# A change to a kernel

A Trainium2 kernel in raw Bass. Each change is traced through the code before it is run; then its result is given, and at the end why.

## The inputs

From the reference program:

~~~python
kernel_name = 'mk_conv_preact_d2_conv_nhwc512_r2_5e03ec'
_drawn_inputs = setup_inputs
def setup_inputs(seed: int=0):
    np.random.seed(seed)
    _w = jnp.asarray
    def _rec_inputs():
        import jax
        import jax.numpy as jnp
        _gk = jax.random.key(seed)
        x = -0.0003929 + 0.9999 * jax.random.normal(jax.random.fold_in(_gk, 1), (8, 32, 32, 256), jnp.float32)
        return x
    x = _rec_inputs()
    def _L0_conv_setup():
        import jax, jax.numpy as jnp
        import numpy as np
        DIM = 256
        NUM_HEADS = 8
        B, NW, W = (8, 32, 32)
        key = jax.random.key(seed)
        k1, k2, k3 = jax.random.split(key, 3)
        x = jax.random.normal(k1, (B, NW, W, DIM), dtype=jnp.float32)
        w_qkv = jax.random.normal(k2, (DIM, 3 * DIM), dtype=jnp.float32) * DIM ** (-0.5)
        w_proj = jax.random.normal(k3, (DIM, DIM), dtype=jnp.float32) * DIM ** (-0.5)
        b_proj = jnp.zeros((DIM,), dtype=jnp.float32)
        return {'x': x, 'w_qkv': w_qkv, 'w_proj': w_proj, 'b_proj': b_proj}
    _L0_conv_all = _L0_conv_setup()
    _L0_conv_in = {k: v for k, v in _L0_conv_all.items() if k in ('w_qkv', 'w_proj', 'b_proj')}
    del _L0_conv_all
    def _L1_conv_setup():
        import jax, jax.numpy as jnp
        import numpy as np
        key = jax.random.key(seed)
        k1, k2, k3, k4, k5 = jax.random.split(key, 5)
        B, H, W, C = (4, 32, 32, 256)
        ratio = 8
        d = C // ratio
        x = jax.random.normal(k1, (B, H, W, C), dtype=jnp.float32)
        Wq = jax.random.normal(k2, (C, d), dtype=jnp.float32) * np.sqrt(2.0 / C)
        Wk = jax.random.normal(k3, (C, d), dtype=jnp.float32) * np.sqrt(2.0 / C)
        Wv = jax.random.normal(k4, (C, C), dtype=jnp.float32) * np.sqrt(2.0 / C)
        gamma = jax.random.normal(k5, (1,), dtype=jnp.float32)
        return {'x': x, 'Wq': Wq, 'Wk': Wk, 'Wv': Wv, 'gamma': gamma}
    _L1_conv_all = _L1_conv_setup()
    _L1_conv_in = {k: v for k, v in _L1_conv_all.items() if k in ('Wq', 'Wk', 'Wv', 'gamma')}
    del _L1_conv_all
    return {'x': x, 'L0_conv_w_qkv': _L0_conv_in['w_qkv'], 'L0_conv_w_proj': _L0_conv_in['w_proj'], 'L0_conv_b_proj': _L0_conv_in['b_proj'], 'L1_conv_Wq': _L1_conv_in['Wq'], 'L1_conv_Wk': _L1_conv_in['Wk'], 'L1_conv_Wv': _L1_conv_in['Wv'], 'L1_conv_gamma': _L1_conv_in['gamma']}
def setup_inputs(seed=0):
    import zlib
    import numpy as np
    out = dict(_drawn_inputs(seed))
    spreads = {'L0_conv_b_proj': (0.0, 0.1)}
    factors = {}
    for name, (base, spread) in spreads.items():
        noise = np.random.default_rng([zlib.crc32(name.encode()), seed]).standard_normal(out[name].shape)
        drawn = base * np.exp(spread * noise) if base else spread * noise
        out[name] = jnp.asarray(drawn.astype(out[name].dtype))
    for name, factor in factors.items():
        out[name] = (out[name] * factor).astype(out[name].dtype)
    return out
~~~

## The kernel

This version passes the check below. Parts that the changes do not touch are left out, as marked.

~~~python
import concourse.bass as bass
from concourse import mybir
from contextlib import ExitStack
F32 = mybir.dt.float32
F16 = mybir.dt.float16
ALU = mybir.AluOpType
ACT = mybir.ActivationFunctionType
X = mybir.AxisListType.X
P = 128
IMAGES, TOKENS, CH = 8, 1024, 256
TILES = TOKENS // P
CT = CH // P
CHUNK = 512
CHUNKS = TOKENS // CHUNK
TPC = CHUNK // P
HEADS, DH = 8, 32
WIN = 32
GROUP = 8
DVE_HIGH = (1, 3, 4)
VCOL = CH + 2
EPS = 1e-5
ROW_SCALE = 2.0 ** 15
def nth(b, per, n):
    return b * per + n
def build(nc, x, w_qkv, w_proj, b_proj, wq1, wk1, wv1, gamma, ident_d, group_d, masks_d, out):
    x_v = x.rearrange("b (t y) w c -> b t (y w) c", t=TILES)
    out_v = out.rearrange("b (t y) w c -> b t (y w) c", t=TILES)
    with ExitStack() as ctx:
        def sb(name, shape, dt=F32):
            return ctx.enter_context(nc.sbuf_tensor(name, shape, dt))
        def sem(name):
            return ctx.enter_context(nc.semaphore(name))
# ... lines 33 to 92 left out
        pa = ctx.enter_context(nc.psum_tensor("pa", [P, 4, CHUNK], F32))
        pb = ctx.enter_context(nc.psum_tensor("pb", [P, 4, CHUNK], F32))
# ... lines 95 to 123 left out
        a_oh = sem("a_oh")
        a_ol = sem("a_ol")
        a_ox = sem("a_ox")
        b_copy = sem("b_copy")
        b_qk = sem("b_qk")
        b_qkh = sem("b_qkh")
        b_qkl = sem("b_qkl")
        b_stack = sem("b_stack")
        b_v = sem("b_v")
        b_vh = sem("b_vh")
        b_vl = sem("b_vl")
        b_s = sem("b_s")
        b_max = sem("b_max")
# ... lines 137 to 146 left out
        b_yfac = sem("b_yfac")
        b_y = sem("b_y")
        b_out = [sem(f"b_out{j}") for j in range(4)]
        n_ = {k: {e: sem(f"{k}n_{e}") for e in (
# ... lines 151 to 161 left out
            "r",
            "nb",
            "xn",
            "nh",
            "nl",
        )} for k in "ab"}
        bufs = {"a": dict(src=xin, xT=a_xT, xn=xn32, nh=a_nh, nl=a_nl, ps=pa, col=384, **norm["a"], **{"s_" + k: v for k, v in n_["a"].items()}),
                "b": dict(src=x1, xT=b_xT, xn=xn32, nh=b_nh, nl=b_nl, ps=pb, col=0, **norm["b"], **{"s_" + k: v for k, v in n_["b"].items()})}
        def after(eng, s, value):
            if not (isinstance(value, int) and value <= 0):
                eng.wait_ge(s, value)
        def all_steps(eng, first, second):
            def peeled(half, i):
                half(i, *(0 <= n < IMAGES for n in (i, i - 1, i + 1, i + 2)))
            for i in range(-1, 2):
                peeled(first, i)
                peeled(second, i)
            with eng.Fori(2, IMAGES - 3) as i:
                first(i, True, True, True, True)
                second(i, True, True, True, True)
            for i in range(IMAGES - 3, IMAGES + 1):
                peeled(first, i)
                peeled(second, i)
        def split3(out_ap, lhs, rhs, start=True, stop=True):
            (lh, ll), (rh, rl) = lhs, rhs
            nc.tensor.matmul(out_ap, lh, rh, start=start, stop=False)
            nc.tensor.matmul(out_ap, lh, rl, start=False, stop=False)
            return nc.tensor.matmul(out_ap, ll, rh, start=False, stop=stop)
        def last_image(b):
            return isinstance(b, int) and b == IMAGES - 1
        def result_bank(b, it):
            if last_image(b):
                it = it % 6
                return pa[:, it, :] if it < 4 else pb[:, it - 2, :]
            return pb[:, 2 + it % 2, :]
        def out_banks(g):
            return pa[:].rearrange("p w (t g su i) -> p g (w t) su i", t=TILES, g=2, i=4)[:, g]
        def out_parts(part, g):
            return o_src[:].rearrange("p s u l g (n i) -> p l g n (s u) i", i=4)[:, part, g]
        def store_pair(eng, b, j):
            dst = out_v[b] if isinstance(b, int) else out_v[bass.ds(b, 1)].rearrange("o t p c -> (o t) p c")
            eng.wait_ge(b_y, nth(b, 8, 2 * j + 2))
            eng.nop(nofuse=True)
            eng.dma_start(dst[2 * j:2 * j + 2].rearrange("t p c -> p t c"), y[:, 2 * j:2 * j + 2, :]).then_inc(b_out[j], 16)
        block = ctx.enter_context(nc.Block())
        @block.sync
        def _(sp):
            sp.dma_start(ident[:], ident_d).then_inc(s_const, 16)
            def load(b):
                for c in range(CHUNKS):
                    after(sp, n_["a"]["tr"], nth(b, 4, 0))
                    sp.nop(nofuse=True)
                    after(sp, a_xb, nth(b, 1, 0))
                    sp.nop(nofuse=True)
                    src = x_v[b] if isinstance(b, int) else x_v[bass.ds(b, 1)].rearrange("o t p c -> (o t) p c")
                    sp.dma_start(xin[:, c * TPC:(c + 1) * TPC, :],
                                 src[c * TPC:(c + 1) * TPC].rearrange("t p c -> p t c")).then_inc(a_load[c], 16)
            def b_stacks(b):
                sp.wait_ge(b_qkl, nth(b, 2, 2))
                sp.nop(nofuse=True)
                after(sp, b_st, nth(b, 8, 0))
                sp.nop(nofuse=True)
                sp.dma_start(q_stack[0:64, :], qk_hl[0:64, :]).then_inc(b_stack, 16)
                sp.dma_start(k_stack[32:96, :], qk_hl[64:128, :]).then_inc(b_stack, 16)
                sp.dma_start(q_stack[64:96, :], qk_hl[0:32, :]).then_inc(b_stack, 16)
                sp.dma_start(k_stack[0:32, :], qk_hl[64:96, :]).then_inc(b_stack, 16)
            def a_regroup(b):
                sp.wait_ge(a_ol, nth(b, 2, 2))
                sp.nop(nofuse=True)
                after(sp, a_y, nth(b, 4, 0))
                sp.nop(nofuse=True)
                for r in range(4):
                    for s in range(4):
                        sp.dma_start(o_dst[32 * s:32 * s + 32, r], o_src[32 * r:32 * r + 32, s]).then_inc(a_ox, 16)
            def first(i, b, o, m, f):
                for j in range(3):
                    if o: store_pair(sp, i - 1, j)
            def second(i, b, o, m, f):
                if m: a_regroup(i + 1)
                if f and not (isinstance(i, int) and i + 3 >= IMAGES): load(i + 3)
                if m: b_stacks(i + 1)
            sp.dma_start(wp_f, w_proj.rearrange("(a p) n -> p a n", p=P)).then_inc(s_wp, 16)
            for n, w in enumerate((wq1, wq1, wk1, wk1)):
                sp.dma_start(wqk1_f[:, :, n * 32:(n + 1) * 32], w.rearrange("(a p) n -> p a n", p=P)).then_inc(s_wqk1, 16)
            load(0)
            second(-2, False, False, False, True)
            all_steps(sp, first, second)
            for j in range(4):
                sp.wait_ge(b_out[j], nth(IMAGES, 16, 0))
        @block.tensor
        def _(pe):
            def transposes(k, b, jobs):
                u = bufs[k]
                for j in jobs:
                    c, ct = divmod(j, CT)
                    if k == "a":
                        bank = j
                        pe.wait_ge(a_load[c], nth(b, 16, 16))
                        after(pe, a_sub, nth(b, 2, 0))
                    else:
                        bank = 2 + j % 2
                        pe.wait_ge(a_x1, nth(b, 4, 2 * (c + 1)))
                        if j < 2:
                            after(pe, b_vl, nth(b, 4, j - 1))
                        else:
                            pe.wait_ge(u["s_xt"], nth(b, 4, j - 1))
                    for t in range(TPC):
                        last = nc.tensor.transpose(u["ps"][:, bank, t * P:(t + 1) * P],
                                                   u["src"][:, c * TPC + t, ct * P:(ct + 1) * P], ident[:])
                    last.then_inc(u["s_tr"], 1)
            def group_mean(k, b):
                u = bufs[k]
                pe.wait_ge(u["s_mv"], nth(b, 2, 2))
                if k == "a":
                    after(pe, b_qkl, nth(b, 2, -2))
                nc.tensor.matmul(pb[:, 2, u["col"]:u["col"] + CT], group_avg[:], u["mv"][:, :, 0], start=True, stop=True).then_inc(u["s_gm"], 1)
            def group_var(k, b):
                u = bufs[k]
                pe.wait_ge(u["s_var"], nth(b, 1, 1))
                nc.tensor.matmul(pb[:, 3, u["col"]:u["col"] + CT], group_avg[:], u["e"][:], start=True, stop=True).then_inc(u["s_gv"], 1)
            def project_T(out_ap, wh, wl, cols, c, nh, nl):
                tok = slice(c * CHUNK, (c + 1) * CHUNK)
                for ct in range(CT):
                    last = split3(out_ap, (wh[:, ct, cols], wl[:, ct, cols]), (nh[:, ct, tok], nl[:, ct, tok]),
                                  start=(ct == 0), stop=(ct == CT - 1))
                return last
            def project(out_ap, lhs, wh, wl, cols):
                for ct in range(CT):
                    last = split3(out_ap, (lhs[0][:, ct], lhs[1][:, ct]), (wh[:, ct, cols], wl[:, ct, cols]),
                                  start=(ct == 0), stop=(ct == CT - 1))
                return last
            def a_project_qk(b, c, ds):
                for d in ds:
                    pe.wait_ge(n_["a"]["nl"], nth(b, 4, 2 * c + 2))
                    if c == 0:
                        after(pe, a_ol, nth(b, 2, 0))
                    elif d < 2:
                        pe.wait_ge(a_qe, nth(b, 4, d + 1))
                    elif isinstance(b, int) and b == 0:
                        pe.wait_ge(a_ke, nth(b, 4, d - 1))
                    else:
                        pe.wait_ge(a_x1, nth(b, 4, d - 3))
                    project_T(pa[:, d, :], wqkv_h, wqkv_l, slice(d * P, (d + 1) * P), c, a_nh, a_nl).then_inc(a_qk, 1)
            def a_project_v(b, js):
                for j in js:
                    if j < 2:
                        after(pe, b_exp, nth(b, 8, -8))
                    else:
                        pe.wait_ge(a_ve, nth(b, 4, j - 1))
                    for t in range(2):
                        tok = slice((2 * j + t) * P, (2 * j + t + 1) * P)
                        last = project(pb[:, j % 2, t * CH:(t + 1) * CH], (a_nh[:, :, tok], a_nl[:, :, tok]),
                                       wqkv_h, wqkv_l, slice(2 * CH, 3 * CH))
                    last.then_inc(a_v, 1)
            def a_scores(b, ts):
                if ts[0] == 0:
                    pe.wait_ge(a_qe, nth(b, 4, 4))
                    pe.wait_ge(a_ke, nth(b, 4, 4))
                    pe.nop(nofuse=True)
                if ts[0] == TPC:
                    pe.wait_ge(a_sub, nth(b, 2, 1))
                    pe.nop(nofuse=True)
                for t in ts:
                    for g in range(2):
                        for w in range(4):
                            n = t * 4 + w
                            tok = slice(n * WIN, (n + 1) * WIN)
                            for r in range(4):
                                rows = slice(32 * r, 32 * r + 32)
                                col = (2 * (t % TPC) + g) * WIN
                                last = nc.tensor.matmul(pa[32 * w:32 * w + 32, r, col:col + WIN],
                                                        qkT[rows, g, tok], qkT[rows, 2 + g, tok], start=True, stop=True)
                if ts[-1] % TPC == TPC - 1:
                    last.then_inc(a_s, 1)
            def a_output(b, b_next, ts):
                if ts[0] == 0:
                    pe.wait_ge(a_pt, nth(b, 2, 2))
                    pe.nop(nofuse=True)
                    if b_next:
                        pe.wait_ge(n_["a"]["xt"], nth(b, 4, 8))
                        pe.nop(nofuse=True)
                for t in ts:
                    for g in range(2):
                        for r in range(4):
                            h = 4 * g + r
                            blk = (r * 8 + 2 * (t % TPC) + g) * WIN
                            for w in range(4):
                                rows = slice(32 * w, 32 * w + 32)
                                col = (2 * t + g) * WIN
                                last = nc.tensor.matmul(pa[32 * r:32 * r + 32, w, col:col + WIN], v_tok[rows, t, h * DH:(h + 1) * DH],
                                                        pT[rows, t // TPC, blk:blk + WIN], start=True, stop=True)
                if ts[-1] == TILES - 1:
                    last.then_inc(a_o, 1)
            def a_projection(b, b_next, js):
                for j in js:
                    pe.wait_ge(a_ox, nth(b, 256, 256))
                    if j >= 2:
                        pe.wait_ge(a_x1, nth(b, 4, j - 1))
                    elif b_next:
                        pe.wait_ge(a_ke, nth(b, 4, j + 5))
                    for t in range(2):
                        h = 2 * j + t
                        lhs = [o_dst[:, h % 4, :, part, h // 4, :] for part in (0, 1)]
                        last = project(pa[:, 2 + j % 2, t * CH:(t + 1) * CH], lhs, wp_h, wp_l, slice(0, CH))
                    last.then_inc(a_y, 1)
            def b_project_qk(b, c):
                pe.wait_ge(n_["b"]["nl"], nth(b, 4, 2 * c + 2))
                project_T(pb[:, 2 + c, :], wqk1_h, wqk1_l, slice(0, P), c, b_nh, b_nl).then_inc(b_qk, 1)
            def b_project_v(b, f, js):
                for j in js:
                    if f and j == 0:
                        pe.wait_ge(n_["a"]["ve"], nth(b, 1, 3))
                    if j < 2:
                        after(pe, b_y, nth(b, 8, j - 1))
                    else:
                        pe.wait_ge(b_vl, nth(b, 4, j - 1))
                    for t in range(2):
                        tok = slice((2 * j + t) * P, (2 * j + t + 1) * P)
                        last = project(pb[:, 2 + j % 2, t * CH:(t + 1) * CH], (b_nh[:, :, tok], b_nl[:, :, tok]), wv1_h, wv1_l, slice(0, CH))
                    last.then_inc(b_v, 1)
            def b_energy(b, it, b_next):
                pe.wait_ge(b_stack, nth(b, 64, 64))
                if it == 0 and b_next:
                    pe.wait_ge(a_ve, nth(b, 4, 8))
                elif it == 0:
                    after(pe, b_exp, nth(b, 8, 0))
                else:
                    pe.wait_ge(b_max, nth(b, 8, it))
                for c in range(CHUNKS):
                    last = nc.tensor.matmul(pb[:, c, :], k_stack[0:96, it * P:(it + 1) * P],
                                            q_stack[0:96, c * CHUNK:(c + 1) * CHUNK], start=True, stop=True)
                last.then_inc(b_s, 1)
            def b_max_rows(b):
                pe.wait_ge(b_dup, nth(b, 1, 1))
                for it in range(TILES):
                    last = nc.tensor.matmul(pb[96:98, it // TPC, (it % TPC) * P:(it % TPC + 1) * P],
                                            max_dup[:, it, :], ident[:], start=True, stop=True)
                last.then_inc(b_row, 1)
            def b_energy_T(b, jt):
                if jt == 0:
                    pe.wait_ge(b_rowl, nth(b, 1, 1))
                else:
                    pe.wait_ge(b_exp, nth(b, 8, jt))
                for c in range(CHUNKS):
                    last = nc.tensor.matmul(pb[:, c, :], q_stack[0:98, jt * P:(jt + 1) * P],
                                            k_stack[0:98, c * CHUNK:(c + 1) * CHUNK], start=True, stop=True)
                last.then_inc(b_st, 1)
            def b_output(b, it, b_next, jts=range(TILES)):
                if last_image(b):
                    pe.wait_ge(b_el, nth(b, 8, jts[-1] + 1))
                    if it >= 6:
                        pe.wait_ge(b_y, nth(b, 8, it - 5))
                elif jts[0] == 0:
                    pe.wait_ge(b_el, nth(b, 8, 8))
                    if it >= 2:
                        pe.wait_ge(b_y, nth(b, 8, it - 1))
                    elif b_next:
                        pe.wait_ge(b_qkl, nth(b, 2, 3 + it))
                    else:
                        pe.wait_ge(b_vl, nth(b, 4, 4))
                rows = slice(it * P, (it + 1) * P)
                for jt in jts:
                    last = split3(result_bank(b, it)[:, 0:CH + 1], (e_h[:, jt, rows], e_l[:, jt, rows]),
                                  (v_h[:, jt, 0:CH + 1], v_l[:, jt, 0:CH + 1]), start=(jt == 0), stop=(jt == TILES - 1))
                if jts[-1] == TILES - 1:
                    last.then_inc(b_pv, 1)
            def first(i, b, o, m, f):
                for it in range(4):
                    if o and not last_image(i - 1): b_output(i - 1, it, b, range(0, 4))
                    if m and it < 2: a_scores(i + 1, (2 * it + 4,))
                    if b and it == 1: b_energy(i, 0, m)
                    if f and it == 3: transposes("a", i + 2, range(4))
                    if o and not last_image(i - 1): b_output(i - 1, it, b, range(4, 8))
                    if b and it >= 1: b_energy(i, it, m)
                    if m and it < 2: a_scores(i + 1, (2 * it + 5,))
                for it in range(4, 8):
                    if o and last_image(i - 1):
                        if it >= 6: b_output(i - 1, it, b)
                        continue
                    if o: b_output(i - 1, it, b, range(0, 4))
                    late = it == 4 and not f
                    if m and not late: a_output(i + 1, f, (2 * it - 8,))
                    if b and it == 7: b_energy(i, it, m)
                    if m and it == 7: a_output(i + 1, f, (7,))
                    if o: b_output(i - 1, it, b, range(4, 8))
                    if m and late: a_output(i + 1, f, (0,))
                    if m and it < 7: a_output(i + 1, f, (2 * it - 7,))
                    if b and it < 7: b_energy(i, it, m)
                    if f and it == 4: group_mean("a", i + 2)
                    if f and it == 5: group_var("a", i + 2)
            def outputs_behind(b, jts):
                for jt in jts:
                    if jt == 0:
                        pe.wait_ge(b_vl, nth(b, 4, 4))
                    for it in range(6):
                        b_output(b, it, False, (jt,))
            def second(i, b, o, m, f):
                if b: b_max_rows(i)
                if b: b_project_v(i, f, (0, 1))
                if b: b_energy_T(i, 0)
                if b: b_project_v(i, f, (2,))
                if f: a_project_qk(i + 2, 0, (0,))
                if b: b_energy_T(i, 1)
                if f: a_project_qk(i + 2, 0, (1,))
                if b and not f: b_project_v(i, f, (3,))
                if b: b_energy_T(i, 2)
                if f: a_project_qk(i + 2, 0, (2, 3))
                if b: b_energy_T(i, 3)
                if f: a_project_qk(i + 2, 1, (0,))
                if last_image(i): outputs_behind(i, (0,))
                if b: b_energy_T(i, 4)
                if b and f: b_project_v(i, f, (3,))
                if last_image(i): outputs_behind(i, (1,))
                if f: a_project_qk(i + 2, 1, (1,))
                if b: b_energy_T(i, 5)
                if last_image(i): outputs_behind(i, (2,))
                if m: a_projection(i + 1, f, (0, 1))
                if b: b_energy_T(i, 6)
                if last_image(i): outputs_behind(i, (3,))
                if m: a_projection(i + 1, f, (2,))
                if m: transposes("b", i + 1, (0, 1))
                if m: a_projection(i + 1, f, (3,))
                if b: b_energy_T(i, 7)
                if last_image(i): outputs_behind(i, range(4, 8))
                if f: a_project_qk(i + 2, 1, (2,))
                if f: a_project_qk(i + 2, 1, (3,))
                if m: transposes("b", i + 1, (2, 3))
                for j in range(4):
                    if f: a_scores(i + 2, (j,))
                    if m and j == 1: group_var("b", i + 1)
                    if f: a_project_v(i + 2, (j,))
                    if m and j == 0: group_mean("b", i + 1)
                for c in range(CHUNKS):
                    if m: b_project_qk(i + 1, c)
            pe.wait_ge(s_const, 80)
            pe.wait_ge(s_wmax, 1)
            nc.tensor.transpose(pb[0:5, 0, 0:P], wmax[:], ident[:]).then_inc(s_wmaxT, 1)
            pe.wait_ge(s_diag, 1)
            nc.tensor.matmul(pb[:, 1, 0:5], ones5[:], wmax_diag[:], start=True, stop=True).then_inc(s_unit_ps, 1)
            first(-2, False, False, False, True)
            pe.wait_ge(s_ready, 1)
            second(-2, False, False, False, True)
            pe.wait_ge(s_ready, 5)
            pe.wait_ge(s_pool, 5)
            all_steps(pe, first, second)
        @block.scalar
        def _(act):
            def copy_T(k, b, jobs):
                u = bufs[k]
                for j in jobs:
                    c, ct = divmod(j, CT)
                    act.wait_ge(u["s_tr"], nth(b, 4, j + 1))
                    nc.scalar.activation(u["xT"][:, ct, c * CHUNK:(c + 1) * CHUNK], u["ps"][:, j if k == "a" else 2 + j % 2, :], ACT.Copy).then_inc(u["s_xt"], 1)
            def normalise(k, b, last):
                u = bufs[k]
                act.wait_ge(u["s_nb"], nth(b, 1, 1))
                for c in range(CHUNKS):
                    for ct in range(CT):
                        j = c * CT + ct
                        if last is not None:
                            act.wait_ge(n_[last[0]]["nl"], nth(last[1], 4, j + 1))
                        if k == "a":
                            src = u["xT"][:, ct, :].rearrange("p (w t k) -> p t w k", w=4, k=WIN)[:, c * TPC:(c + 1) * TPC]
                            dst = u["xn"][:, j, :].rearrange("p (t w k) -> p t w k", w=4, k=WIN)
                        else:
                            src, dst = u["xT"][:, ct, c * CHUNK:(c + 1) * CHUNK], u["xn"][:, j, :]
                        nc.scalar.activation(dst, src, ACT.Identity,
                                             scale=u["r"][:, ct:ct + 1], bias=u["nb"][:, ct:ct + 1]).then_inc(u["s_xn"], 1)
            def a_copy_q(b, c):
                for d in range(2):
                    act.wait_ge(a_qk, nth(b, 8, 4 * c + d + 1))
                    after(act, a_s, nth(b, 2, 0))
                    for u in range(2):
                        last = nc.scalar.activation(
                            qkT[:, d, c * CHUNK:(c + 1) * CHUNK].rearrange("p (n s u i) -> p u n s i", s=4, u=2, i=4)[:, u],
                            pa[:, d, :].rearrange("p (n i u s) -> p u n s i", s=4, u=2, i=4)[:, u], ACT.Copy, scale=f_q[:, 0:1])
                    last.then_inc(a_qe, 1)
            def a_copy_v(b, js):
                for j in js:
                    act.wait_ge(a_v, nth(b, 4, j + 1))
                    after(act, a_o, nth(b, 1, 0))
                    nc.scalar.activation(v_tok[:, 2 * j:2 * j + 2, :].rearrange("p t n -> p (t n)"), pb[:, j % 2, :], ACT.Copy).then_inc(a_ve, 1)
            def a_exponential(b, c):
                act.wait_ge(a_sub, nth(b, 2, c + 1))
                nc.scalar.activation(s32[:, c, :], s32[:, c, :], ACT.Exp).then_inc(a_exp, 1)
            def a_out_high(b):
                act.wait_ge(a_o, nth(b, 1, 1))
                after(act, a_ox, nth(b, 256, 0))
                for g in range(2):
                    last = nc.scalar.activation(out_parts(0, g), out_banks(g), ACT.Copy)
                last.then_inc(a_oh, 1)
            def b_qk_high(b):
                for c in range(CHUNKS):
                    act.wait_ge(b_qk, nth(b, 2, c + 1))
                    nc.scalar.activation(qk_h[:, c * CHUNK:(c + 1) * CHUNK], pb[:, 2 + c, :], ACT.Copy).then_inc(b_qkh, 1)
            def b_v_high(b, js):
                for j in js:
                    act.wait_ge(b_v, nth(b, 4, j + 1))
                    after(act, b_pv, nth(b, 8, 0))
                    nc.scalar.activation(v_h[:, 2 * j:2 * j + 2, 0:CH], pb[:, 2 + j % 2, :].rearrange("p (t n) -> p t n", t=2), ACT.Copy).then_inc(b_vh, 1)
            def b_row_high(b):
                act.wait_ge(b_row, nth(b, 1, 1))
                nc.scalar.activation(max_row[96:98, :], pb[96:98, 0:2, :].rearrange("p a n -> p (a n)"), ACT.Copy).then_inc(b_rowh, 1)
            def b_exponential(b, jt):
                act.wait_ge(b_st, nth(b, 8, jt + 1))
                after(act, b_el, nth(b, 8, jt - 1))
                src = pb[:, 0:2, :].rearrange("p a n -> p (a n)")
                if jt not in DVE_HIGH:
                    nc.scalar.activation(e_h[:, jt, :], src, ACT.Exp, scale=f_energy[:, 0:1])
                nc.scalar.activation(e32[:, jt % 2, :], src, ACT.Exp, scale=f_energy[:, 0:1]).then_inc(b_exp, 1)
            def first(i, b, o, m, f):
                if m: a_exponential(i + 1, 1)
                if f: copy_T("a", i + 2, range(4))
                if f: normalise("a", i + 2, ("b", i) if b else ("a", i + 1) if m else None)
                if m: a_out_high(i + 1)
            def second(i, b, o, m, f):
                if b: b_row_high(i)
                if b: b_v_high(i, (0, 1))
                if b: b_exponential(i, 0)
                if o: store_pair(act, i - 1, 3)
                if b: b_exponential(i, 1)
                if b: b_v_high(i, (2,) if f else (2, 3))
                if b: b_exponential(i, 2)
                if f: a_copy_q(i + 2, 0)
                if b: b_exponential(i, 3)
                if b: b_exponential(i, 4)
                if b and f: b_v_high(i, (3,))
                if f: a_copy_q(i + 2, 1)
                for jt in range(5, 7):
                    if b: b_exponential(i, jt)
                if m: copy_T("b", i + 1, (0, 1))
                if b: b_exponential(i, 7)
                if m: copy_T("b", i + 1, (2, 3))
                if f: a_copy_v(i + 2, (0, 1))
                if m: normalise("b", i + 1, ("a", i + 2) if f else ("b", i))
                if f: a_copy_v(i + 2, (2, 3))
                if m: b_qk_high(i + 1)
                if f: a_exponential(i + 2, 0)
# ... lines 600 to 605 left out
            def weights_high(ns):
                for n in ns:
                    w, h, l, u = scaled[n]
                    nc.scalar.activation(h, w, ACT.Copy, scale=unit_inv[:, u:u + 1]).then_inc(s_high, 1)
# ... lines 610 to 616 left out
        def _(dve):
            def stats(k, b, chunks=range(CHUNKS)):
                u = bufs[k]
                for c in chunks:
                    for ct in range(CT):
                        dve.wait_ge(u["s_xt"], nth(b, 4, c * CT + ct + 1))
                        nc.vector.bn_stats(u["st"][:, ct, c, :], u["xT"][:, ct, c * CHUNK:(c + 1) * CHUNK]).then_inc(u["s_bn"], 1)
                if chunks[-1] != CHUNKS - 1:
                    return
                dve.wait_ge(u["s_bn"], nth(b, 4, 4))
                dve.nop(nofuse=True)
                for ct in range(CT):
                    nc.vector.bn_aggr(u["mv"][:, ct, :], u["st"][:, ct].rearrange("p c s -> p (c s)")).then_inc(u["s_mv"], 1)
            def group_mean(k, b):
                u = bufs[k]
                dve.wait_ge(u["s_gm"], nth(b, 1, 1))
                nc.vector.tensor_scalar(u["gm"][:], pb[:, 2, u["col"]:u["col"] + CT], -1.0, None, ALU.mult).then_inc(u["s_gmc"], 1)
                dve.wait_ge(u["s_gmc"], nth(b, 1, 1))
                nc.vector.tensor_tensor(u["d"][:], u["mv"][:, :, 0], u["gm"][:], ALU.add).then_inc(u["s_dev"], 1)
                dve.wait_ge(u["s_dev"], nth(b, 1, 1))
                nc.vector.tensor_tensor(u["e"][:], u["d"][:], u["d"][:], ALU.mult).then_inc(u["s_sq"], 1)
                dve.wait_ge(u["s_sq"], nth(b, 1, 1))
                nc.vector.tensor_tensor(u["e"][:], u["e"][:], u["mv"][:, :, 1], ALU.add).then_inc(u["s_var"], 1)
            def group_scale(k, b):
                u = bufs[k]
                dve.wait_ge(u["s_gv"], nth(b, 1, 1))
                nc.vector.tensor_scalar(u["ve"][:], pb[:, 3, u["col"]:u["col"] + CT], EPS, None, ALU.add).then_inc(u["s_ve"], 1)
            def norm_high(k, b):
                u = bufs[k]
                for c in range(CHUNKS):
                    for ct in range(CT):
                        j = c * CT + ct
                        dve.wait_ge(u["s_xn"], nth(b, 4, j + 1))
                        after(dve, a_v if k == "a" else b_v, nth(b, 4, 0))
                        nc.vector.tensor_copy(u["nh"][:, ct, c * CHUNK:(c + 1) * CHUNK], u["xn"][:, j, :]).then_inc(u["s_nh"], 1)
            def a_copy_k(b, c):
                for d in range(2, 4):
                    dve.wait_ge(a_qk, nth(b, 8, 4 * c + d + 1))
                    after(dve, a_s, nth(b, 2, 0))
                    nc.vector.tensor_copy(qkT[:, d, c * CHUNK:(c + 1) * CHUNK], pa[:, d, :]).then_inc(a_ke, 1)
            heads4 = dict(n=8, k=WIN)
            def a_maximum(b, c):
                dve.wait_ge(a_s, nth(b, 2, c + 1))
                s = pa[:, :, 0:CH].rearrange("p r (n k) -> p r n k", **heads4)
                m = a_rmax[:, c, :].rearrange("p (r n) -> p r n", r=4)
                nc.vector.tensor_reduce(m, s, X, ALU.max).then_inc(a_max, 1)
                dve.wait_ge(a_max, nth(b, 2, c + 1))
                nc.vector.tensor_tensor(s32[:, c, :].rearrange("p (r n k) -> p r n k", r=4, k=WIN), s,
                                        m.unsqueeze(3).broadcast_to([P, 4, 8, WIN]), ALU.subtract).then_inc(a_sub, 1)
            def a_row_sum(b, c):
                dve.wait_ge(a_exp, nth(b, 2, c + 1))
                nc.vector.tensor_reduce(a_rsum[:, c, :], s32[:, c, :].rearrange("p (n k) -> p n k", k=WIN), X, ALU.add).then_inc(a_sum, 1)
                dve.wait_ge(a_sum, nth(b, 2, c + 1))
                nc.vector.reciprocal(a_rinv[:, c, :], a_rsum[:, c, :]).then_inc(a_inv, 1)
            def a_transpose(b, c):
                dve.wait_ge(a_prob, nth(b, 2, c + 1))
                after(dve, a_o, nth(b, 1, 0))
                nc.vector.transpose(pT[:, c, :], s32[:, c, :]).then_inc(a_pt, 1)
            def a_out_low(b, g):
                dve.wait_ge(a_oh, nth(b, 1, 1))
                nc.vector.tensor_tensor(out_parts(1, g), out_banks(g), out_parts(0, g), ALU.subtract).then_inc(a_ol, 1)
            def a_residual(b, js):
                dve.wait_ge(a_xb, nth(b, 1, 1))
                after(dve, n_["b"]["tr"], nth(b, 4, 0))
                for j in js:
                    after(dve, b_copy, nth(b, 4, j - 3))
                    dve.wait_ge(a_y, nth(b, 4, j + 1))
                    nc.vector.scalar_tensor_tensor(x1[:, 2 * j:2 * j + 2, :].rearrange("p t n -> p (t n)"), pa[:, 2 + j % 2, :], f_proj[:, 0:1],
                                                   xb[:, 2 * j:2 * j + 2, :].rearrange("p t n -> p (t n)"), ALU.mult, ALU.add).then_inc(a_x1, 1)
            def b_qk_low(b):
                after(dve, b_stack, nth(b, 64, 0))
                for c in range(CHUNKS):
                    dve.wait_ge(b_qkh, nth(b, 2, c + 1))
                    cols = slice(c * CHUNK, (c + 1) * CHUNK)
                    nc.vector.scalar_tensor_tensor(qk_hl[:, cols], qk_h[:, cols], masks[:, 0:1], pb[:, 2 + c, :],
                                                   ALU.mult, ALU.add).then_inc(b_qkl, 1)
            def b_v_low(b, js):
                for j in js:
                    dve.wait_ge(b_vh, nth(b, 4, j + 1))
                    nc.vector.tensor_tensor(v_l[:, 2 * j:2 * j + 2, 0:CH], pb[:, 2 + j % 2, :].rearrange("p (t n) -> p t n", t=2),
                                            v_h[:, 2 * j:2 * j + 2, 0:CH], ALU.subtract).then_inc(b_vl, 1)
            def b_maximum(b, it):
                dve.wait_ge(b_s, nth(b, 8, it + 1))
                nc.vector.tensor_reduce(max_neg[:, it:it + 1], pb[:, 0:2, :].rearrange("p a n -> p (a n)"),
                                        X, ALU.max, negate=True).then_inc(b_max, 1)
            def b_duplicate(b):
                dve.wait_ge(b_max, nth(b, 8, 8))
                nc.vector.tensor_scalar(max_dup[:], max_neg[:].unsqueeze(2).broadcast_to([P, TILES, 2]),
                                        1.0 / ROW_SCALE, None, ALU.mult).then_inc(b_dup, 1)
            def b_row_low(b):
                dve.wait_ge(b_rowh, nth(b, 1, 1))
                nc.vector.scalar_tensor_tensor(k_stack[96:98, :], max_row[96:98, :], masks[96:98, 1:2],
                                               pb[96:98, 0:2, :].rearrange("p a n -> p (a n)"), ALU.mult, ALU.add).then_inc(b_rowl, 1)
            def b_exp_low(b, jt):
                dve.wait_ge(b_exp, nth(b, 8, jt + 1))
                if jt in DVE_HIGH:
                    nc.vector.tensor_copy(e_h[:, jt, :], e32[:, jt % 2, :]).then_inc(b_eh, 1)
                    dve.wait_ge(b_eh, nth(b, len(DVE_HIGH), DVE_HIGH.index(jt) + 1))
                nc.vector.tensor_tensor(e_l[:, jt, :], e32[:, jt % 2, :], e_h[:, jt, :], ALU.subtract).then_inc(b_el, 1)
            def b_result(b, it):
                dve.wait_ge(b_copy, nth(b, 4, it // 2 + 1))
                dve.wait_ge(b_pv, nth(b, 8, it + 1))
                nc.vector.reciprocal(y_inv[:, it:it + 1], result_bank(b, it)[:, CH:CH + 1]).then_inc(b_yinv, 1)
                dve.wait_ge(b_yinv, nth(b, 8, it + 1))
                nc.vector.tensor_tensor(y_fac[:, it:it + 1], y_inv[:, it:it + 1], f_out[:, 0:1], ALU.mult).then_inc(b_yfac, 1)
                dve.wait_ge(b_yfac, nth(b, 8, it + 1))
                nc.vector.scalar_tensor_tensor(y[:, it, :], result_bank(b, it)[:, 0:CH], y_fac[:, it:it + 1], y[:, it, :],
                                               ALU.mult, ALU.add).then_inc(b_y, 1)
            def first(i, b, o, m, f):
                if m: a_row_sum(i + 1, 0)
                if o: b_result(i - 1, 0)
                if m: a_transpose(i + 1, 0)
                if b: b_maximum(i, 0)
                if b: b_maximum(i, 1)
                if o: b_result(i - 1, 1)
                if m: a_maximum(i + 1, 1)
                if b: b_maximum(i, 2)
                if m: a_row_sum(i + 1, 1)
                if o: b_result(i - 1, 2)
                if m: a_transpose(i + 1, 1)
                if b: b_maximum(i, 3)
                if o: b_result(i - 1, 3)
                if f: stats("a", i + 2)
                if b: b_maximum(i, 4)
                if f: group_mean("a", i + 2)
                if o: b_result(i - 1, 4)
                if b: b_maximum(i, 5)
                if f: group_scale("a", i + 2)
                if o: b_result(i - 1, 5)
                if b: b_maximum(i, 6)
                if f: norm_high("a", i + 2)
                if o: b_result(i - 1, 6)
                if b: b_maximum(i, 7)
                if b: b_duplicate(i)
                if o: b_result(i - 1, 7)
            def second(i, b, o, m, f):
                if m: a_out_low(i + 1, 0)
                if b: b_row_low(i)
                if b: b_v_low(i, (0,))
                if m: a_out_low(i + 1, 1)
                if b: b_v_low(i, (1,))
                if b: b_exp_low(i, 0)
                if b: b_v_low(i, (2,))
                if b: b_exp_low(i, 1)
                if b and not f: b_v_low(i, (3,))
                if b: b_exp_low(i, 2)
                if f: a_copy_k(i + 2, 0)
                if b: b_exp_low(i, 3)
                if b: b_exp_low(i, 4)
                if b and f: b_v_low(i, (3,))
                if m: a_residual(i + 1, (0,))
                if b: b_exp_low(i, 5)
                if m: a_residual(i + 1, (1, 2))
                if b: b_exp_low(i, 6)
                if m: a_residual(i + 1, (3,))
                if m: stats("b", i + 1, (0,))
                if f: a_copy_k(i + 2, 1)
                if m: stats("b", i + 1, (1,))
                if m: group_mean("b", i + 1)
                if b: b_exp_low(i, 7)
                if m: group_scale("b", i + 1)
                if m: norm_high("b", i + 1)
                if f: a_maximum(i + 2, 0)
                if m: b_qk_low(i + 1)
            chain = [0]
            def link(ins):
                chain[0] += 1
                ins.then_inc(s_chain, 1)
                dve.wait_ge(s_chain, chain[0])
# ... lines 786 to 791 left out
            dve.wait_ge(s_wmaxT, 1)
            link(nc.vector.tensor_reduce(wmax_all[:], pb[0:5, 0, 0:P], X, ALU.max))
            link(nc.vector.tensor_scalar(wmax_all[:], wmax_all[:], 1e-30, 2.0, ALU.max, ALU.mult))
            link(nc.vector.memset(ones5[:], 1.0))
            nc.vector.tensor_scalar(wmax_diag[:], ident[0:5, 0:5], wmax_all[:, 0:1], None, ALU.mult).then_inc(s_diag, 1)
            dve.wait_ge(s_unit_ps, 1)
            link(nc.vector.tensor_copy(unit[:], pb[:, 1, 0:5]))
            nc.vector.reciprocal(unit_inv[:], unit[:]).then_inc(s_unit, 1)
            link(nc.vector.scalar_tensor_tensor(f_q[:], unit[:, 0:1], DH ** -0.5, unit[:, 0:1], ALU.mult, ALU.mult))
# ... lines 801 to 803 left out
            def weights_low(ns):
                for n in ns:
                    w, h, l, u = scaled[n]
                    dve.wait_ge(s_high, n + 1)
                    nc.vector.scalar_tensor_tensor(l, w, unit_inv[:, u:u + 1], h, ALU.mult, ALU.subtract).then_inc(s_ready, 1)
            weights_low((0,))
            first(-2, False, False, False, True)
            weights_low(range(1, 5))
            second(-2, False, False, False, True)
            all_steps(dve, first, second)
        @block.gpsimd
        def _(pool):
            def rstd(k, b):
                u = bufs[k]
                pool.wait_ge(u["s_ve"], nth(b, 1, 1))
                nc.gpsimd.tensor_tensor(u["r"][:], u["ve"][:], minus_half[:], ALU.pow).then_inc(u["s_r"], 1)
                pool.wait_ge(u["s_r"], nth(b, 1, 1))
                nc.gpsimd.tensor_tensor(u["nb"][:], u["gm"][:], u["r"][:], ALU.mult).then_inc(u["s_nb"], 1)
            def norm_low(k, b):
                u = bufs[k]
                for c in range(CHUNKS):
                    for ct in range(CT):
                        j = c * CT + ct
                        cols = slice(c * CHUNK, (c + 1) * CHUNK)
                        pool.wait_ge(u["s_nh"], nth(b, 4, j + 1))
                        nc.gpsimd.tensor_tensor(u["nl"][:, ct, cols], u["xn"][:, j, :], u["nh"][:, ct, cols], ALU.subtract).then_inc(u["s_nl"], 1)
            def add_bias(b):
                for c in range(CHUNKS):
                    pool.wait_ge(a_load[c], nth(b, 16, 16))
                after(pool, a_x1, nth(b, 4, 0))
                nc.gpsimd.tensor_tensor(xb[:], xin[:], bias[:].unsqueeze(1).broadcast_to([P, TILES, CH]), ALU.add).then_inc(a_xb, 1)
            def a_probabilities(b, c):
                pool.wait_ge(a_inv, nth(b, 2, c + 1))
                v = s32[:, c, :].rearrange("p (n k) -> p n k", k=WIN)
                nc.gpsimd.tensor_tensor(v, v, a_rinv[:, c, :].unsqueeze(2).broadcast_to([P, 32, WIN]), ALU.mult).then_inc(a_prob, 1)
            def b_keep(b, j):
                pool.wait_ge(a_x1, nth(b, 4, j + 1))
                after(pool, b_out[j], nth(b, 16, 0))
                pool.nop(nofuse=True)
                nc.gpsimd.tensor_copy(y[:, 2 * j:2 * j + 2, :], x1[:, 2 * j:2 * j + 2, :]).then_inc(b_copy, 1)
            def first(i, b, o, m, f):
                if m: a_probabilities(i + 1, 0)
                if m: a_probabilities(i + 1, 1)
                if b: b_keep(i, 0)
                if f: rstd("a", i + 2)
                if f: norm_low("a", i + 2)
                for j in (1, 2):
                    if b: b_keep(i, j)
            def second(i, b, o, m, f):
                if b: b_keep(i, 3)
                if f: add_bias(i + 2)
                if m: rstd("b", i + 1)
                if m: norm_low("b", i + 1)
# ... lines 857 to 868 left out
_INS = ["x", "L0_conv_w_qkv", "L0_conv_w_proj", "L0_conv_b_proj", "L1_conv_Wq", "L1_conv_Wk", "L1_conv_Wv", "L1_conv_gamma"]
def kernel(**inputs):
# ... lines 871 to 883 left out
    args = [nc.dram_tensor(name, a.shape, _mybir.dt.from_np(a.dtype), kind="ExternalInput").ap() for name, a in arrays.items()]
    out = nc.dram_tensor("out_0", (IMAGES, 32, 32, CH), _mybir.dt.float32, kind="ExternalOutput").ap()
# ... lines 886 to 889 left out
~~~

## The check

Each version is built for the chip and then run in the instruction-level simulator with its race detector on. The run must end, and the outputs must be finite and agree with the reference within bounds. A version can fail by a data race, a semaphore race, a deadlock, NaN or inf, wrong values, a read of memory that it has not written, or a refusal by the build. The simulator fills memory that was never written with NaN and refuses most reads of bytes that still belong to an earlier tile. The race detector takes semaphore waits and drains, with what follows from them, as order. Queue order serves between TensorE's matmuls and transposes, except in the row-tile case below; on another engine it does not order a compute instruction's write after an earlier compute instruction's read, whatever the distance. It also counts as data races, when nothing orders them, two engines on one PSUM bank and 32-partition quadrant, reads included; two matmuls from different row tiles of one tiling mode into one bank and quadrant; and two Pool instructions in which different Q7 cores both read or both write the same 16 partitions, the cores being counted from each operand's start partition. A wait on an engine's compute instruction covers its earlier compute instructions. Most reads of SBUF or PSUM bytes last written under another tensor's name are refused, padding included.

## Change 1, to the kernel above

~~~diff
--- before.py
+++ after.py
@@ -189,11 +189,15 @@
             return nc.tensor.matmul(out_ap, ll, rh, start=False, stop=stop)
         def last_image(b):
             return isinstance(b, int) and b == IMAGES - 1
+        def early(b):
+            if isinstance(b, int) and IMAGES - 2 <= b < IMAGES:
+                return 6 if last_image(b) else 2
+            return 0
         def result_bank(b, it):
             if last_image(b):
                 it = it % 6
                 return pa[:, it, :] if it < 4 else pb[:, it - 2, :]
-            return pb[:, 2 + it % 2, :]
+            return pa[:, it, :] if it < early(b) else pb[:, 2 + it % 2, :]
         def out_banks(g):
             return pa[:].rearrange("p w (t g su i) -> p g (w t) su i", t=TILES, g=2, i=4)[:, g]
         def out_parts(part, g):
@@ -406,19 +410,17 @@
                     last = nc.tensor.matmul(pb[:, c, :], q_stack[0:98, jt * P:(jt + 1) * P],
                                             k_stack[0:98, c * CHUNK:(c + 1) * CHUNK], start=True, stop=True)
                 last.then_inc(b_st, 1)
-            def b_output(b, it, b_next, jts=range(TILES)):
-                if last_image(b):
+            def b_output(b, it, jts=range(TILES)):
+                if it < early(b):
                     pe.wait_ge(b_el, nth(b, 8, jts[-1] + 1))
-                    if it >= 6:
-                        pe.wait_ge(b_y, nth(b, 8, it - 5))
                 elif jts[0] == 0:
                     pe.wait_ge(b_el, nth(b, 8, 8))
-                    if it >= 2:
+                    if last_image(b):
+                        pe.wait_ge(b_y, nth(b, 8, it - 5))
+                    elif it >= early(b) + 2:
                         pe.wait_ge(b_y, nth(b, 8, it - 1))
-                    elif b_next:
-                        pe.wait_ge(b_qkl, nth(b, 2, 3 + it))
                     else:
-                        pe.wait_ge(b_vl, nth(b, 4, 4))
+                        pe.wait_ge(b_qkl, nth(b, 2, 3 + it % 2))
                 rows = slice(it * P, (it + 1) * P)
                 for jt in jts:
                     last = split3(result_bank(b, it)[:, 0:CH + 1], (e_h[:, jt, rows], e_l[:, jt, rows]),
@@ -427,23 +429,22 @@
                     last.then_inc(b_pv, 1)
             def first(i, b, o, m, f):
                 for it in range(4):
-                    if o and not last_image(i - 1): b_output(i - 1, it, b, range(0, 4))
+                    out_tile = it + early(i - 1) if o else TILES
+                    if out_tile < TILES: b_output(i - 1, out_tile, range(0, 4))
                     if m and it < 2: a_scores(i + 1, (2 * it + 4,))
                     if b and it == 1: b_energy(i, 0, m)
                     if f and it == 3: transposes("a", i + 2, range(4))
-                    if o and not last_image(i - 1): b_output(i - 1, it, b, range(4, 8))
+                    if out_tile < TILES: b_output(i - 1, out_tile, range(4, 8))
                     if b and it >= 1: b_energy(i, it, m)
                     if m and it < 2: a_scores(i + 1, (2 * it + 5,))
                 for it in range(4, 8):
-                    if o and last_image(i - 1):
-                        if it >= 6: b_output(i - 1, it, b)
-                        continue
-                    if o: b_output(i - 1, it, b, range(0, 4))
+                    out_tile = it + early(i - 1) if o else TILES
                     late = it == 4 and not f
+                    if out_tile < TILES: b_output(i - 1, out_tile, range(0, 4))
                     if m and not late: a_output(i + 1, f, (2 * it - 8,))
                     if b and it == 7: b_energy(i, it, m)
                     if m and it == 7: a_output(i + 1, f, (7,))
-                    if o: b_output(i - 1, it, b, range(4, 8))
+                    if out_tile < TILES: b_output(i - 1, out_tile, range(4, 8))
                     if m and late: a_output(i + 1, f, (0,))
                     if m and it < 7: a_output(i + 1, f, (2 * it - 7,))
                     if b and it < 7: b_energy(i, it, m)
@@ -451,10 +452,11 @@
                     if f and it == 5: group_var("a", i + 2)
             def outputs_behind(b, jts):
                 for jt in jts:
-                    if jt == 0:
+                    if jt == 0 and early(b):
                         pe.wait_ge(b_vl, nth(b, 4, 4))
-                    for it in range(6):
-                        b_output(b, it, False, (jt,))
+                        pe.wait_ge(a_ol, nth(min(b + 1, IMAGES - 1), 2, 2))
+                    for it in range(early(b)):
+                        b_output(b, it, (jt,))
             def second(i, b, o, m, f):
                 if b: b_max_rows(i)
                 if b: b_project_v(i, f, (0, 1))
@@ -468,21 +470,20 @@
                 if f: a_project_qk(i + 2, 0, (2, 3))
                 if b: b_energy_T(i, 3)
                 if f: a_project_qk(i + 2, 1, (0,))
-                if last_image(i): outputs_behind(i, (0,))
+                outputs_behind(i, (0,))
                 if b: b_energy_T(i, 4)
                 if b and f: b_project_v(i, f, (3,))
-                if last_image(i): outputs_behind(i, (1,))
+                outputs_behind(i, (1,))
                 if f: a_project_qk(i + 2, 1, (1,))
                 if b: b_energy_T(i, 5)
-                if last_image(i): outputs_behind(i, (2,))
+                outputs_behind(i, (2,))
                 if m: a_projection(i + 1, f, (0, 1))
                 if b: b_energy_T(i, 6)
-                if last_image(i): outputs_behind(i, (3,))
+                outputs_behind(i, (3,))
                 if m: a_projection(i + 1, f, (2,))
                 if m: transposes("b", i + 1, (0, 1))
                 if m: a_projection(i + 1, f, (3,))
                 if b: b_energy_T(i, 7)
-                if last_image(i): outputs_behind(i, range(4, 8))
                 if f: a_project_qk(i + 2, 1, (2,))
                 if f: a_project_qk(i + 2, 1, (3,))
                 if m: transposes("b", i + 1, (2, 3))
@@ -491,6 +492,7 @@
                     if m and j == 1: group_var("b", i + 1)
                     if f: a_project_v(i + 2, (j,))
                     if m and j == 0: group_mean("b", i + 1)
+                outputs_behind(i, range(4, 8))
                 for c in range(CHUNKS):
                     if m: b_project_qk(i + 1, c)
             pe.wait_ge(s_const, 80)
@@ -722,33 +724,36 @@
                 dve.wait_ge(b_yfac, nth(b, 8, it + 1))
                 nc.vector.scalar_tensor_tensor(y[:, it, :], result_bank(b, it)[:, 0:CH], y_fac[:, it:it + 1], y[:, it, :],
                                                ALU.mult, ALU.add).then_inc(b_y, 1)
+            def b_results(b, n):
+                for it in range(0 if n == 0 else n + early(b), min(n + early(b) + 1, TILES)):
+                    b_result(b, it)
             def first(i, b, o, m, f):
                 if m: a_row_sum(i + 1, 0)
-                if o: b_result(i - 1, 0)
+                if o: b_results(i - 1, 0)
                 if m: a_transpose(i + 1, 0)
                 if b: b_maximum(i, 0)
                 if b: b_maximum(i, 1)
-                if o: b_result(i - 1, 1)
+                if o: b_results(i - 1, 1)
                 if m: a_maximum(i + 1, 1)
                 if b: b_maximum(i, 2)
                 if m: a_row_sum(i + 1, 1)
-                if o: b_result(i - 1, 2)
+                if o: b_results(i - 1, 2)
                 if m: a_transpose(i + 1, 1)
                 if b: b_maximum(i, 3)
-                if o: b_result(i - 1, 3)
+                if o: b_results(i - 1, 3)
                 if f: stats("a", i + 2)
                 if b: b_maximum(i, 4)
                 if f: group_mean("a", i + 2)
-                if o: b_result(i - 1, 4)
+                if o: b_results(i - 1, 4)
                 if b: b_maximum(i, 5)
                 if f: group_scale("a", i + 2)
-                if o: b_result(i - 1, 5)
+                if o: b_results(i - 1, 5)
                 if b: b_maximum(i, 6)
                 if f: norm_high("a", i + 2)
-                if o: b_result(i - 1, 6)
+                if o: b_results(i - 1, 6)
                 if b: b_maximum(i, 7)
                 if b: b_duplicate(i)
-                if o: b_result(i - 1, 7)
+                if o: b_results(i - 1, 7)
             def second(i, b, o, m, f):
                 if m: a_out_low(i + 1, 0)
                 if b: b_row_low(i)
~~~

### Trace

1. The hunks, in order.
 - Helpers: `early(b)` is 2 for image 6, 6 for image 7, else 0. `result_bank` sends tiles 0 and 1 of image 6 to `pa[:, 0]` and `pa[:, 1]`.
 - `b_output`: the `b_next` argument goes. Early tiles wait on `b_el` per `jt`; other tiles wait on `b_el`, then `b_y` or `b_qkl`.
 - PE `first`: `out_tile = it + early(i - 1)`, and the last-image branch goes.
 - `outputs_behind`: adds a wait on `a_ol` and loops over `early(b)` tiles.
 - PE `second`: calls are unconditional, and the `range(4, 8)` call moves behind the transposes, group matmuls and scores.
 - DVE: `b_results(b, n)` replaces `b_result`.

2. Do the helpers work with the Fori variable? `all_steps` peels i = -1..1, runs Fori over 2..4, and peels 5..8. For a non-int `b`, `isinstance` fails and `early` gives 0, so `jt == 0 and early(b)` is false and `range(0)` is empty. For i = -2, -1 and 8 it is also 0. `min(b + 1, ...)` is evaluated only for ints 6 and 7. In the Fori body `out_tile = it`, so the queue is as before. With `o` false, `out_tile` is 8 and skipped.

3. Tile coverage.
 - Image 6: `outputs_behind(6, ...)` does tiles 0 and 1. In `first(7)`, it = 0..5 gives tiles 2..7, and it = 6, 7 give 8 and 9, skipped.
 - Image 7: tiles 0..5 behind, then `first(8)` gives 6 and 7.
 - DVE, image 6: n=0 is `range(0, 3)`, n=1 is tile 3, up to n=5 as tile 7; n=6 is `range(8, 8)`, n=7 is empty.
 - DVE, image 7: n=0 is 0..6, n=1 is 7, the rest empty. For early 0, n gives tile n alone.
 - `b_pv` increments on `jts[-1] == TILES - 1`. For image 6 tiles 0 and 1 bring 49 and 50, and `b_result` waits for `nth(6, 8, it + 1)`. Orders agree.

4. Are pa banks 0 and 1 free in `second(6)`? f is False there, so no `a_project_qk` and no `a_scores(8)`. `a_projection(7)` writes `pa[:, 2 + j % 2]`, banks 2 and 3, and `a_residual` reads those. Transposes "b" use pb. The last users are `a_output(7)` and the reads through `out_banks(g)`. ACT reads in `a_out_high(7)`, ending in `a_oh`; DVE waits `a_oh` and increments `a_ol` after each `a_out_low`. The new `pe.wait_ge(a_ol, nth(7, 2, 2))` is 16, all of them, and the ACT reads follow through the DVE wait. Earlier copies and maxima of image 7 precede on those queues. The row-tiled `a_output` matmuls into these banks are ordered by the same chain. No open pair.

5. Data for early tiles. `pe.wait_ge(b_vl, nth(6, 4, 4))` = 28 covers v_l, and through `b_vh` v_h. `b_el >= 48 + jt + 1` covers e_l, and e_h through DVE's `b_exp` wait; ACT writes e_h before the e32 instruction that increments. For `jt` in DVE_HIGH e_h is DVE's own earlier write. Accumulation: start at jt=0, stop at jt=7, and nothing else writes pa 0 or 1 between, so no flag clearing hits the open groups. Tiles 0 and 1 have separate banks.

6. Could PE in `second(6)` hang?
 - Before `energy_T(4)`: it needs `b_vl` 28. `b_project_v(6, (3,))` is issued before `energy_T(2)`, and DVE runs `b_v_low(3)` before `b_exp_low(2)`. `a_ol` is at the head of DVE `second`.
 - jt=1, 2 and 3 need `b_el` 50, 51, 52. DVE reaches exp_low 3 and 4 before `a_residual(7, (0,))`, the first DVE step needing PE's projection. ACT exp 3 and 4 need `energy_T` 3 and 4, both issued before, and `b_el` 50 and 51.
 - `energy_T(6)` needs exp 5, which needs `b_el` 52. Projection 2 needs `a_x1` 29, from residual 0, for which projection 0 is already issued.
 - `copy_T(0, 1)` on ACT needs transposes issued after projection 2; exp 7 follows it and needs `energy_T(7)`, whose own wait is exp 6, earlier on ACT.

7. Is the move of jt 4..7 needed or harmful? DVE does stats b, `group_mean("b")`, then `b_exp_low(6, 7)`. That group mean waits on PE's `group_mean`, now issued in the j loop ahead of `outputs_behind(6, range(4, 8))`. PE `group_var` waits `s_var`, which comes before exp_low 7 on DVE. Stats chunk 1 needs ACT `copy_T(2, 3)`, after exp 7, whose energy is issued. So `b_el` 56 arrives with no cycle. `b_project_qk(7)` comes behind and nothing before `b_el` 56 needs it. For i = 7, m and f are False, so the move changes no order.

8. Tiles 2..7 of image 6 in `first(7)`. Tile 2 takes the else branch: `b_qkl >= nth(6, 2, 3)` = 15, the read of pb bank 2 by `b_qk_low(7)` c=0. Tile 3 waits for 16, bank 3. Tile 4 waits `b_y >= 51`, meaning tile 2 is read from bank 2; tile 7 waits 54, tile 5 read. For early 0 the else branch has it = 0, 1 and the same values as before. The removed `b_vl` branch served only `b_next` False with a non-last image, which never occurs.

9. Interleaving in `first(7)`. DVE runs tiles 0, 1, 2, then maxima 0 and 1, tile 3, maximum 2, tile 4. PE issues tile 2, half of tile 3, energy 0, rest of tile 3, energy 1, tile 4 (needs `b_y` 51), energy 2 (needs `b_max` 58). Each wait is on an earlier DVE item whose PE feed is already issued. Tile 6 (`b_y` 53) needs maximum 2 and tile 4, both fed. `b_copy` for image 6 is from steps already run by Pool.

10. Reuse of pa 0 and 1 by image 7. In `second(7)`, PE's `b_project_v(7)` j=1 waits `b_y >= 56`, all reads of image 6, before `outputs_behind(7, ...)`. Banks 2 and 3 of pa were released by `a_x1` 32, on which the transposes waited in `second(6)`. The pb banks 2 and 3 are released by `b_vl` 32. e_h and v_h of image 6 are rewritten only after ACT `b_v_high(7)` waits `b_pv >= 56`; DVE's writes follow that by `b_vh` and `b_exp`.

11. Image 7's tail. Tile 6 waits `b_el` 64 and `b_y` 57, tile 0 read from pa bank 0; tile 7 waits 58. DVE handles tiles 0..6 in one run; tile 6 waits for `b_pv` 63, and PE needs only tile 0's result for it. `b_copy` 32 comes from `b_keep(7, 3)`, fed by ACT's store of pair 3, which waits `b_y` 56. That closes.

12. Bank collisions: DVE reads of pa 0 and 1 in `first(7)` meet no PE write, since m and f are False. The Trainium skill's PSUM page guards by bank and quadrant; PE then works in pb, in banks handed over by semaphore.

13. Weighing: no fault found. The riskiest access is PE's early write of image 6's tiles into `pa[:, 0]` and `pa[:, 1]` after the image 7 attention output; `pe.wait_ge(a_ol, nth(min(b + 1, IMAGES - 1), 2, 2))` closes it. The forecast is that the version passes.

Verdict before the run: it passes the check (chance of passing: 93 in 100).

### Result

The version passed the check.

## Why change 1 passed

A near version deadlocked:

~~~text
DeadlockException: Deadlock detected!
simulate(): machine quiescent with 5 timeline(s) still parked — deadlock:
  The program has branches, so an instruction said to be still to come may never run.
  Core 0: PE is stuck at I-7086 (EventSemaphore, just before kernel.py:187): b_vl (Sem143) is 32 and must be >= 36. Everything found on this core that adds to it has run; DVE I-9447 (TensorTensor, kernel.py:698) is the last in program order.
  Core 0: ACT is stuck at I-9875 (EventSemaphore, just after kernel.py:209): barrier_Pool_Activation_PE_DVE_SP_release (Sem97) is 0 and must be >= 1. PL I-9884 (EventSemaphore) would add 4, but comes 1 instruction after I-9883, where PL is stuck.
[cut]
~~~

From that version to this one:

~~~diff
--- before.py
+++ after.py
@@ -191,5 +191,5 @@
             return isinstance(b, int) and b == IMAGES - 1
         def early(b):
-            if isinstance(b, int) and b >= IMAGES - 2:
+            if isinstance(b, int) and IMAGES - 2 <= b < IMAGES:
                 return 6 if last_image(b) else 2
             return 0
~~~

The easiest place to break is the drain step. `all_steps` peels `range(IMAGES - 3, IMAGES + 1)`, so `second(8, ...)` runs on PE with `b` False, and the change now calls `outputs_behind(i, (0,))` there without a guard. Only `early` decides whether it does anything. In this version `IMAGES - 2 <= b < IMAGES` makes `early(8)` 0, so `if jt == 0 and early(b)` skips the waits and `range(early(b))` is empty.

In the near version `b >= IMAGES - 2` admits 8. `last_image(8)` is False, so `early(8)` is 2 and PE executes `pe.wait_ge(b_vl, nth(b, 4, 4))`, which is 8*4+4 = 36. Eight images with four `b_v_low` increments each give 32. The message says exactly that: `b_vl` "is 32 and must be >= 36", and everything that adds to it has run. The other engine shown, ACT, is parked on a release barrier, likely the closing one.

The deciding rule comes from the code and the message: a wait must not ask for more increments than the program makes. For the early tiles of image 6, `pa[:, 0]` and `pa[:, 1]` are released by `a_ol` >= 16, and that DVE work itself follows ACT's reads through `a_oh`.

On a chip. No chip run of this version is shown, and a pass in the simulator leaves that open.

The trace in hindsight. The forecast was right. Step 2 decided it: it evaluated `early` at the peeled value 8 and got 0, the value the near version gets wrong. Steps 4, 8 and 10 close the bank handovers; their counts 16, 15, 51, 54, 56 and 32 recount correctly. Step 13 names the write into `pa[:, 0]` and `pa[:, 1]` as riskiest, while the near version broke at the range bound of step 2. The pass settles, for the simulator, the wait-cycle questions of steps 6, 7 and 9.

To carry over. When a change turns guarded calls into unconditional ones that a helper on the image index switches off, evaluate the helper at every peeled index, the drain step past the last image included, and compare each wait with the total number of increments made.
